# A change to a kernel

A Trainium2 kernel in raw Bass. Each change is traced through the code before it is run; then its result is given, and at the end why.

## The inputs

From the reference program:

~~~python
kernel_name = 'mk_prb_d1_jaxref_r8_8b0793'
~~~

The reference program's inputs, by name, type and shape:

~~~text
L0_attn_x: float32 [8, 512, 128]
L0_attn_Wq_down: float32 [128, 1024]
L0_attn_Wk_down: float32 [128, 1024]
L0_attn_Wv_down: float32 [128, 1024]
L0_attn_Wq_up_c: float32 [64, 4]
L0_attn_Wq_up_e: float32 [64, 4]
L0_attn_Wk_up_c: float32 [64, 4]
L0_attn_Wk_up_e: float32 [64, 4]
L0_attn_Wv_up: float32 [64, 8]
L0_attn_Wc: float32 [128, 128]
L0_ffn_Wqkv: float32 [6, 128, 3072]
L0_ffn_q_scale: float32 [6, 64]
L0_ffn_k_scale: float32 [6, 64]
L0_ffn_Wo: float32 [6, 1024, 128]
L0_ffn_ln_g: float32 [6, 128]
L0_ffn_ln_b: float32 [6, 128]
L0_ffn_W1: float32 [6, 128, 682]
L0_ffn_b1: float32 [6, 682]
L0_ffn_W2: float32 [6, 341, 128]
L0_ffn_b2: float32 [6, 128]
~~~

## The kernel

This version passes the check below. Parts that the changes do not touch are left out, as marked.

~~~python
import math
from contextlib import ExitStack
import numpy as np
import concourse.bass as bass
from concourse import mybir
F32, F32R, BF16 = mybir.dt.float32, mybir.dt.float32r, mybir.dt.bfloat16
ACT = mybir.ActivationFunctionType
ALU = mybir.AluOpType
AX = mybir.AxisListType
P = 128
B, T, C = 8, 512, 128
TT = T // P
NTOK = B * T
HEADS, DA, LAT = 16, 8, 64
DEPTH, D, WIN = 6, 64, 32
HP = HEADS // 2
INNER = HEADS * D
FF = 341
# ... lines 19 to 26 stand in the diff
    inv_freq = (f32(1.0) / np.power(f32(10000.0), half / f32(D))).astype(f32)
    t = np.arange(T, dtype=f32)
    freqs = (t[:, None] * inv_freq[None, :]).astype(f32)
    freqs = np.concatenate([freqs, freqs], -1)
    base = ((half + f32(0.4 * D)) / f32(1.4 * D)).astype(f32)
# ... lines 32 to 46 left out
    sa = np.concatenate([np.zeros((T, 4), f32), np.sin(fr) * s4], -1)
    ca, sa = np.tile(ca, (1, HEADS)).T, np.tile(sa, (1, HEADS)).T
    qs = f32(1.0 / math.sqrt(DA))
    crot = np.stack([ca * qs, sa * qs, ca, sa], 1).astype(f32)
    row, key = np.arange(P), np.arange(2 * WIN)
# ... lines 52 to 58 stand in the diff
        "c_rot": rot, "c_crot": crot, "c_lmask": lmask.astype(bf), "c_tri": tri.astype(bf),
        "c_id": np.eye(P, dtype=f32), "c_idb": np.eye(P, dtype=f32).astype(bf),
        "c_hm": (np.arange(P)[:, None] % 32 // DA == np.arange(4)[None]).astype(f32),
        "c_avg": np.full((P, P), 1.0 / C, f32),
    }
def build(nc, ins, out, layers=DEPTH):
    ctx = ExitStack()
    with ctx:
        def sb(name, shape, dt=F32):
            return ctx.enter_context(nc.sbuf_tensor("sb_" + name, [P] + shape, dt))
# ... lines 69 to 74 left out
        xT = sb("xT", [NTOK])
        ident = sb("ident", [P])
        identb = sb("identb", [P], BF16)
        lmask = sb("lmask", [2, HP * 2 * WIN], BF16)
        tri = sb("tri", [P], BF16)
# ... lines 80 to 88 stand in the diff
        lng = sb("lng", [3])
        rot = sb("rot", [TT, 2, 2, D])
        rots = sb("rots", [TT, 2, 2, D])
        qks = sb("qks", [2, 2, D])
        xs = sb("xs", [WIN + T])
        xs_hi, xs_lo = sb("xs_hi", [2, P], F32R), sb("xs_lo", [2, P], F32R)
# ... lines 95 to 100 left out
        at = [0]
        def take(*shape):
            n = int(np.prod(shape))
            v = area[:, at[0]:at[0] + n]
            at[0] += n
            if len(shape) == 1:
# ... lines 107 to 130 stand in the diff
        ea_ = take(2, (TT + 1) * TT // 2 * P)
        crot = take(4, T)
        ra, rb_ = take(T), take(T)
        yT = take(T)
        xb = take(T)
        wcomb = take(5, P)
        upq, upk, upv = take(2, 16), take(2, 16), take(2, 8)
# ... lines 138 to 155 left out
        def ea(h, qt, k0, k1):
            c0 = qt * (qt + 1) // 2 * P
            return ea_[:, h % 2, c0 + k0:c0 + k1]
        spare = sb("spare", [28])
# ... lines 160 to 174 stand in the diff
        )}
        block = ctx.enter_context(nc.Block())
        def pipeline(eng, step):
            for t in range(LAG):
# ... lines 179 to 184 left out
        def behind(t, i, part, lag):
            s = t - lag
            if (part == 0 and s < 0) or (part == 2 and s >= 2 * TT):
                return None
            return s % TT, i + s // TT
# ... lines 190 to 207 left out
        def _(sp):
# ... lines 209 to 219 left out
            sp.dma_start(wc, ins["Wc"]).then_inc(S["c_weights"], 16)
            sp.dma_start(crot, ins["c_crot"]).then_inc(S["c_weights"], 16)
            def stack(a, hg):
                need(sp, "c_score", (a - 1) * SLOTS + 16 * (hg + 1))
                for side in range(2):
                    for term in range(4):
                        part = (term // 2, term % 2)[side]
                        sp.dma_start(stacks[32 * term:32 * term + 32, side, hg, :].bitcast(F32),
                                     split_qk[32 * hg:32 * hg + 32, side, part, :].bitcast(F32)).then_inc(S[f"stack{hg}"], 16)
            for b in range(B):
                if b == 0:
                    sp.wait_ge(S["c_split"], 4)
                    for hg in range(4):
                        stack(0, hg)
                else:
                    sp.wait_ge(S["ca_sum"], b)
                    sp.dma_start(scr[b - 1], xres[:, 1, :, :]).then_inc(S["ca_out"], 16)
                    sp.wait_ge(S["ca_out"], b * 16)
                sp.dma_start(xres[:, 0, :, :], xd[b]).then_inc(S["res_in"], 16)
                if b < B - 1:
                    sp.wait_ge(S["c_split"], 4 * (b + 2))
                    for hg in range(4):
                        stack(b + 1, hg)
# ... lines 243 to 256 stand in the diff
                if l == 0:
                    sp.wait_ge(S["ca_sum"], B)
                    sp.dma_start(scr[B - 1], xres[:, 1, :, :]).then_inc(S["ca_out"], 16)
                sp.wait_ge(S["mx"], l * B)
                for j, name in enumerate(("ln_g", "ln_b", "b2")):
                    sp.dma_start(lng[:, j:j + 1], ins[name][l]).then_inc(S["w_loaded2"], 16)
# ... lines 263 to 268 stand in the diff
                    sp.dma_start(w2[0:fn, j, :], ins["W2"][l][f0:f0 + fn, :]).then_inc(S["w2_loaded"], 16)
            sp.dma_start(final[:, 0, :, :, :], scratch.rearrange("b t p c -> p b t c")).then_inc(S["f_in"], 16)
            for b in range(B):
                sp.wait_ge(S["f_sum"], b + 1)
                sp.dma_start(od[b], final[:, 1, b, :, :]).then_inc(S["f_out"], 16)
            sp.wait_ge(S["f_out"], B * 16)
        @block.tensor
        def _(pe):
            def mm(o, a, b, start=True, stop=True):
                return nc.tensor.matmul(o, a, b, start=start, stop=stop, skip_group_check=True)
            def split3(o, a_hi, a_lo, b_hi, b_lo):
                mm(o, a_hi, b_hi, True, False)
                mm(o, a_hi, b_lo, False, False)
                return mm(o, a_lo, b_hi, False, True)
            pe.wait_ge(S["const"], 7 * 16)
            for b in range(B):
                if b == 4:
                    pe.wait_ge(S["c_weights"], 8 * 16)
# ... lines 287 to 350 left out
            with pe.Fori(0, layers) as l:
                def mean(b):
# ... lines 353 to 355 left out
                    mm(ps[b % 4][:, :], avg[:, :], lx[:, b, :]).then_inc(S["lmean"], 1)
                def variance(b):
# ... lines 358 to 360 left out
                    mm(ps[4 + b % 4][:, :], avg[:, :], lx[:, b, :]).then_inc(S["lvar"], 1)
                pe.wait_ge(S["gelu"], l * (3 * B))
# ... lines 363 to 381 stand in the diff
                        tt, bt = v
# ... lines 383 to 424 stand in the diff
                            return
# ... lines 426 to 478 stand in the diff
                        pe.wait_ge(S["ev"], (l + 1) * (16 * B))
                        pe.wait_ge(S["sub"], (l + 1) * (8 * B))
                        for b in range(4):
                            mean(b)
                    for wp in range(2):
                        project(2 * wp)
                        turn_qk(2 * wp)
# ... lines 486 to 497 stand in the diff
                        pe.wait_ge(S["xupd"], (l + 1) * (2 * B))
                    variance(b)
# ... lines 500 to 502 left out
                def down(n, e):
                    pe.wait_ge(S["ul"], n * 3 + 3)
                    pe.wait_ge(S["mx"], n - 1 if e else n)
# ... lines 506 to 545 left out
        def _(act):
            def copy(o, i):
                return nc.scalar.activation(o, i, ACT.Copy)
# ... lines 549 to 571 left out
            for i in range(2):
                act.wait_ge(S["wcomb_mm"], i + 1)
                src = ps[4 + i][:, 0:256].rearrange("p (h s d) -> p h s d", h=HEADS, s=2)
# ... lines 575 to 579 left out
            def causal_slot(n, b, part):
# ... lines 581 to 596 left out
                if (n == 15 and part) or n == SLOTS + 15:
                    after = b if n < SLOTS else b + 1
                    act.wait_ge(S["c_pv"], after * HEADS)
                    need(act, "ca_mm", after - 1)
                    copy(yT, ps[4][:, :]).then_inc(S["yT_ready"], 1)
                if n == 15:
                    act.wait_ge(S["v_mm"], b + 1)
                    act.wait_ge(S["v16_zero"], 1)
                    copy(v16.rearrange("p k (h x) -> p k h x", x=P + DA)[:, :, :, 0:DA],
# ... lines 606 to 615 stand in the diff
                def heads_of_tokens(tt, bt):
                    g = (l * B + bt) * 4 + tt
                    act.wait_ge(S["xs_part"], g + 1)
                    c0 = WIN + tt * P
                    copy(xs_hi[:, tt % 2, :], xs[:, c0:c0 + P]).then_inc(S["xs_high"], 1)
                def square_tokens(b):
                    act.wait_ge(S["ldif"], l * B + b + 1)
                    nc.scalar.activation(lx[:, b, :], ld[:, b, :], ACT.Square).then_inc(S["lsq"], 1)
                nc.scalar.preload_act_table_set("natural_log_exp_and_others")
# ... lines 625 to 636 stand in the diff
                        tt, bt = v
                        g = g_of(bt) * 16 + (4 * tt + c)
                        act.wait_ge(S["proj"], g + 1)
                        act.wait_ge(S["ssq_raw"], g)
                        nc.scalar.activation(sqb[:, c % 2, :], pj[c % 2][:, :], ACT.Square).then_inc(S["sq"], 1)
                    def norms(half):
# ... lines 643 to 653 left out
                        act.wait_ge(S["qn"], (g_of(bt) * 16 + 4 * tt + 2 * half))
                        nc.scalar.activation(rn[:, tt % 2, half, :], lnb[:, tt % 2, half, :], ACT.Exp, scale=-0.5)\
                            .then_inc(S["rn"], 1)
                    def turned_qk(c):
                        if not (v := behind(t, i, part, 1)):
                            return
                        tt, bt = v
                        act.wait_ge(S["tr"], g_of(bt) * 16 + (4 * tt + c) + 4)
                        if part == 0 and t == 1:
# ... lines 663 to 676 stand in the diff
                            return
                        tt, bt = v
                        act.wait_ge(S["sub"], g_of(bt) * 8 + 2 * tt + wp + 1)
                        nc.scalar.activation(dd[:, wp, :], dd[:, wp, :], ACT.Exp).then_inc(S["exp"], 1)
                    def turned_p(wp):
                        if not (v := behind(t, i, part, 3)):
                            return
# ... lines 684 to 724 stand in the diff
                heads_of_tokens(0, 0)
                pipeline(act, step)
# ... lines 727 to 731 left out
                for b in range(4):
                    inverse_deviation(b)
                    square_tokens(b + 4)
                    if b == 1:
                        act.wait_ge(S["w1_loaded"], (l + 1) * 16)
                        act.wait_ge(S["mx"], l * B)
                        copy(w1_hi[:, :], w1).then_inc(S["w_split_a"], 1)
                for b in range(4, B):
                    inverse_deviation(b)
                act.wait_ge(S["w_loaded2"], (l + 1) * (9 * 16))
                act.wait_ge(S["w2_loaded"], (l + 1) * (3 * 16))
# ... lines 743 to 775 left out
        def _(dve):
            tt_, ts_ = nc.vector.tensor_tensor, nc.vector.tensor_scalar
            def bc(v, shape, axis):
                return v.unsqueeze(axis).to_broadcast(shape)
            nc.vector.memset(eps[:, :], 1e-5).then_inc(S["eps_set"], 1)
# ... lines 781 to 783 left out
            for name, n in (("sq", 1), ("rotd", 1), ("ssq_raw", 1), ("add", 1), ("tr", 3), ("score", 2), ("yy", 2),
                            ("pt", 2), ("qn", 6), ("ln_part", 3), ("pn", 1), ("oo", 1)):
# ... lines 786 to 792 stand in the diff
                    m = ts_(xtok[:, i, :], xtok[:, i, :], lnm[:, i:i + 1], lnr[:, i:i + 1], ALU.add, ALU.mult)
                m.then_inc(S["ln0_x"], 1)
            for q in range(4):
                tiles = slice(8 * q, 8 * q + 8)
# ... lines 797 to 799 left out
                ts_(lnm[:, tiles], lnm[:, tiles], -1.0 / C, None, ALU.mult).then_inc(S["ln0_mean"], 1)
# ... lines 801 to 804 left out
            dve.wait_ge(S["c_weights"], 8 * 16)
            dve.wait_ge(S["const"], 7 * 16)
            def tokens(a):
                need(dve, "v_mm", a)
                nc.vector.tensor_copy(xb, xT[:, bass.ds(a * T, T)]).then_inc(S["xb_ready"], 1)
            def rope(a, side, stage):
                if stage == 0:
# ... lines 812 to 814 left out
                    tt_(ra, ps[5][:, :], crot[:, 2 * side, :], ALU.mult).then_inc(S["c_rope_part"], 1)
# ... lines 816 to 859 left out
                        rope(b + 1, n // 10 - 2, n % 10 - 2)
            causal(dve, causal_slot)
# ... lines 862 to 872 stand in the diff
                m.then_inc(S["rots_ready"], 1)
                dve.wait_ge(S["rots_ready"], l + 1)
            prepare_weights(0)
            with dve.Fori(0, layers) as l:
                def deviation(b):
                    dve.wait_ge(S["lmean"], l * B + b + 1)
                    dve.wait_ge(S["lx"], l * B + b + 1)
                    tt_(ld[:, b, :], lx[:, b, :], ps[b % 4][:, :], ALU.subtract).then_inc(S["ldif"], 1)
# ... lines 881 to 892 stand in the diff
                    nc.vector.tensor_copy(xs[64:128, c0 + late:c0 + P], xT[64:128, bass.ds(base - 1 + late, P - late)])\
                        .then_inc(S["xs_part"], 1)
                def rests_of_tile(tt, bt):
                    g = (l * B + bt) * 4 + tt
                    c0 = WIN + tt * P
                    dve.wait_ge(S["xs_high"], g + 1)
                    tt_(xs_lo[:, tt % 2, :], xs[:, c0:c0 + P], xs_hi[:, tt % 2, :].bitcast(F32), ALU.subtract)\
                        .then_inc(S["xs_ready"], 1)
                def step(t, i, part):
                    def g_of(bt):
# ... lines 903 to 909 stand in the diff
                        tt, bt = v
                        g = g_of(bt) * 16 + (4 * tt + c)
# ... lines 912 to 914 left out
                        src = bc(pj[c % 2][:, :].rearrange("p (h d) -> p h d", h=8), [P, 2, 8, D], 1)
                        tt_(t12[:, c % 2, :, :].rearrange("p u (h d) -> p u h d", h=8), src,
                            bc(rots[:, tt, s, :, :], [P, 2, 8, D], 2), ALU.mult).then_inc(S["rotd"], 1)
                    def square_sums(c):
# ... lines 919 to 924 left out
                        if c % 2 == 0:
                            dve.wait_ge(S["ln_part"], g_of(bt) * 8 + 2 * tt + half)
# ... lines 927 to 929 left out
                    def shift(wp):
# ... lines 931 to 933 left out
                        m_ = g_of(bt) * 8 + 2 * tt + wp
                        dve.wait_ge(S["score"], m_ + 3)
                        s3 = sbank[:, :].rearrange("p (h k) -> p h k", h=HP)
                        nc.vector.tensor_reduce(smax[:, wp, :], s3, AX.X, ALU.max).then_inc(S["smax"], 1)
                        dve.wait_ge(S["smax"], m_ + 1)
                        dve.wait_ge(S["pt"], m_ + 1)
                        tt_(dd[:, wp, :].rearrange("p (h k) -> p h k", h=HP), s3,
                            bc(smax[:, wp, :], [P, HP, 64], 2), ALU.subtract).then_inc(S["sub"], 1)
                    def sums(lag, wp):
# ... lines 943 to 945 left out
                        m_ = g_of(bt) * 8 + 2 * tt + wp
                        dve.wait_ge(S["exp"], m_ + 1)
                        d3 = dd[:, wp, :].rearrange("p (h k) -> p h k", h=HP)
                        nc.vector.tensor_reduce(ssum[:, wp, :], d3, AX.X, ALU.add).then_inc(S["ssum"], 1)
                        dve.wait_ge(S["ssum"], m_ + 1)
# ... lines 951 to 957 stand in the diff
                            for b in range(B - 1):
                                shift_tokens(b)
                    def update():
                        v = behind(t, i, part, LAG)
# ... lines 962 to 964 left out
                        hf = tt // 2
                        dve.wait_ge(S["oo"], g_of(bt) * 2 + hf + 2)
                        dst = xT[:, bass.ds(bt * T + hf * 256, 256)]
                        tt_(dst, mbank[:, 0:256], dst, ALU.add).then_inc(S["xupd"], 1)
# ... lines 969 to 975 stand in the diff
                        sums(3 - wp, 1 - wp)
                        rotate(2 * wp)
                        rotate(2 * wp + 1)
                        shift(wp)
# ... lines 980 to 993 stand in the diff
                    dve.wait_ge(S["lmul"], l * B + b + 1)
                    ts_(xn_all[:, b * T:(b + 1) * T], lrs[:, b, :], lng[:, 0:1], lng[:, 1:2], ALU.mult, ALU.add)\
                        .then_inc(S["xn"], 1)
                dve.wait_ge(S["xupd"], (l + 1) * (2 * B))
                shift_tokens(B - 1)
                dve.wait_ge(S["w_loaded2"], (l + 1) * (9 * 16))
                deviation(4)
                for b in range(B):
# ... lines 1002 to 1004 left out
                    if b == B - 5:
                        for e in range(2):
                            src = xn_all[:, e * T:(e + 1) * T]
                            dve.wait_ge(S["xn"], l * B + e + 1)
                            nc.vector.tensor_copy(mlp_hi[:, e, :], src).then_inc(S["mhi"], 1)
                            dve.wait_ge(S["mhi"], l * B + e + 1)
                            tt_(mlp_lo[:, e, :], src, mlp_hi[:, e, :].bitcast(F32), ALU.subtract).then_inc(S["mlo"], 1)
                    if b == 2:
                        dve.wait_ge(S["w_split_a"], 2 * l + 1)
                        tt_(w1_lo[:, :], w1, w1_hi[:, :].bitcast(F32), ALU.subtract).then_inc(S["w_split_a"], 1)
# ... lines 1015 to 1018 left out
                def split_tokens(n, first, e):
                    dve.wait_ge(S["aa"], (n - 1) * 3)
                    src = xn_all[:, bass.ds(first * T, T)]
# ... lines 1022 to 1057 left out
        def _(pool):
            pt_ = nc.gpsimd.tensor_tensor
            pool.wait_ge(S["xT_ready"], B)
            nc.gpsimd.memset(v16.rearrange("p a b -> p (a b)"), 0.0).then_inc(S["v16_zero"], 1)
            def mask_q(b, h):
                pool.wait_ge(S[f"stack{h // 4}"], (b + 1) * (8 * 16))
# ... lines 1064 to 1066 left out
            pool.wait_ge(S["const"], 7 * 16)
            for h in range(HEADS):
                mask_q(0, h)
            with pool.Fori(1, B) as b:
                for h in range(HEADS):
# ... lines 1072 to 1078 stand in the diff
                    def g_of(bt):
                        return l * B + bt
                    def add(c):
                        if not (v := behind(t, i, part, 0)):
# ... lines 1083 to 1085 left out
                        pool.wait_ge(S["qn"], g + 5)
# ... lines 1087 to 1091 left out
                    def scale(lag, c):
# ... lines 1093 to 1097 left out
                        pool.wait_ge(S["rn"], g_of(bt) * 8 + (2 * tt + half + 1))
# ... lines 1099 to 1103 left out
                    def normalise(lag, wp):
# ... lines 1105 to 1107 left out
                        m_ = g_of(bt) * 8 + 2 * tt + wp
# ... lines 1109 to 1129 left out
def kernel(L0_attn_x, L0_attn_Wq_down, L0_attn_Wk_down, L0_attn_Wv_down, L0_attn_Wq_up_c, L0_attn_Wq_up_e,
# ... lines 1131 to 1137 left out
    def two_heads(parts):
        n = sum(p.shape[1] for p in parts)
        o = np.zeros((P, 2, n), f32)
        o[0:LAT, 0], o[LAT:P, 1] = np.concatenate(parts, 1), np.concatenate(parts, 1)
        return o
    swap4, zero4 = [1, 0, 3, 2], np.zeros((LAT, 4), f32)
# ... lines 1144 to 1158 stand in the diff
    }
    arrays = {k: np.ascontiguousarray(v) for k, v in arrays.items()}
    nc = bacc.Bacc("TRN2", target_bir_lowering=False, num_devices=1)
    ins = {k: nc.dram_tensor("in_" + k, v.shape, mybir.dt.from_np(v.dtype), kind="ExternalInput").ap()
# ... lines 1163 to 1167 left out
~~~

## The check

Each version is built for the chip and then run in the instruction-level simulator with its race detector on. The run must end, and the outputs must be finite and agree with the reference within bounds. A version can fail by a data race, a semaphore race, a deadlock, NaN or inf, wrong values, a read of memory that it has not written, or a refusal by the build. The simulator fills memory that was never written with NaN and refuses most reads of bytes that still belong to an earlier tile.

## Change 1, to the kernel above

~~~diff
--- before.py
+++ after.py
@@ -19,8 +19,8 @@
 FCH = [(0, 128), (128, 128), (256, FF - 256)]
 MASKED = -1.0e30
 AREA = 25856
-OUT_PARTS = (((6, 3), (5, 1)), ((5, 2), (4, 0)))
-LAG = 6
+OUT_PARTS = ((5, 1), (4, 0))
+LAG = 5
 def shape_constants():
     f32 = np.float32
     half = np.arange(0, D, 2, dtype=f32)
@@ -52,7 +52,7 @@
     q = row % WIN
     ok = (key[None] >= q[:, None]) & (key[None] <= q[:, None] + WIN)
     first = ok & (key[None] >= WIN)
-    lmask = np.stack([np.tile(np.where(np.concatenate([m, ok], 1), 0.0, MASKED), (1, HP // 2)) for m in (first, ok)], 1)
+    lmask = np.stack([np.tile(np.where(np.concatenate([m, ok, ok, ok], 1), 0.0, MASKED), (1, 2)) for m in (first, ok)], 1)
     tri = np.where(np.arange(P)[None] <= np.arange(P)[:, None], 0.0, MASKED)
     bf = mybir.dt.np(BF16)
     return {
@@ -80,9 +80,8 @@
         hm = sb("hm", [4])
         avg = sb("avg", [P])
         eps, guard = sb("eps", [1]), sb("guard", [2])
-        wqk_hi, wqk_lo = sb("wqk_hi", [2 * INNER], F32R), sb("wqk_lo", [2 * INNER], F32R)
-        wo_bd = sb("wo_bd", [HP, 2, C])
-        wvo = sb("wvo", [HEADS, C])
+        wqkv_hi, wqkv_lo = sb("wqkv_hi", [3 * INNER], F32R), sb("wqkv_lo", [3 * INNER], F32R)
+        wo = sb("wo", [HP, C])
         w1_hi, w1_lo = sb("w1_hi", [2 * FF], F32R), sb("w1_lo", [2 * FF], F32R)
         w2_hi, w2_lo = sb("w2_hi", [3, C], F32R), sb("w2_lo", [3, C], F32R)
         b1 = sb("b1", [6])
@@ -107,24 +106,25 @@
                 return v
             names = " ".join("abcde"[:len(shape)])
             return v.rearrange(f"p ({names}) -> p {names}", **dict(zip("abcde", shape)))
-        ysb = take(2, 8, HEADS * WIN)
-        sqb, t12 = take(2, 512), take(2, 2, 512)
-        qsum, qn = take(2, 512), take(4, 512)
-        dd, pT = take(2, 512), take(2, 512)
-        xw = take(TT, 2, C)
-        qbd = take(2, HP, 4, 2, WIN)
+        sqb, t12, qsum = take(2, 512), take(2, 2, 512), take(2, 512)
+        ysb = take(2, 4, HP * 2 * WIN)
+        qn, dd, pT = take(4, 512), take(2, 512), take(2, 512)
+        vt = take(TT, INNER)
+        qT = take(2, HP, P)
+        at_kept = at[0]
+        vsh = take(2, INNER)
         kT = take(HP, WIN + T)
         assert at[0] <= AREA
         at[0] = 0
         xn_all = take(NTOK)
-        wqk_raw, wv_raw = take(2 * INNER), take(HP, C)
+        wqkv_raw = take(3 * INNER)
         w1, w2 = take(2 * FF), take(3, C)
         at_ln = at[0]
         ld, lrs = take(B, T), take(B, T)
         at[0] = at_ln
         gg = take(2, 3, 512)
         uu = take(2, 3, 512)
-        assert at[0] <= AREA - 4096 - HP * (WIN + T)
+        assert max(at[0], at_ln + 2 * NTOK) <= at_kept
         at[0] = 0
         v16 = take(TT, HEADS * (P + DA))
         ptA = take(4, TT, T)
@@ -160,15 +160,15 @@
         ps = [ctx.enter_context(nc.psum_tensor(f"bank{i}", [P, 512], F32)) for i in range(8)]
         pj, rbank, sbank, tbank, ybank, mbank = ps[0:2], ps[2], ps[3], ps[4], ps[5:7], ps[7]
         S = {n: sem(n) for n in (
-            "const", "xload0", "xload1", "xload2", "xload3", "c_weights", "eps_set", "v16_zero", "wo_zero", "w_loaded", "w_loaded2", "w1_loaded", "w2_loaded",
+            "const", "xload0", "xload1", "xload2", "xload3", "c_weights", "eps_set", "v16_zero", "w_loaded", "w_loaded2", "w1_loaded", "w2_loaded",
             "wcomb_mm", "wcomb_ready",
             "ln0_mean", "ln0_sq", "ln0_rstd", "ln0_x", "xn_tr", "xT_ready", "xs_zero",
             "xb_ready", "c_proj", "c_rope", "c_rope_part", "v_mm", "v_ready", "qm_ready", "c_score", "c_max",
             "c_exp", "c_split", "stack0", "stack1", "stack2", "stack3", "c_rec", "c_p", "c_tr", "c_ptev", "c_pv", "yT_ready", "ca_mm", "res_in", "ca_sum", "ca_out",
-            "kT_zero", "w_split", "w_split_h", "w_split_a", "rots_ready", "wvo_mm", "wvo_ready", "xs_part", "xs_high", "xs_ready",
+            "kT_zero", "w_split", "w_split_h", "w_split_a", "rots_ready", "xs_part", "xs_high", "xs_ready",
             "proj", "sq", "rotd", "ssq", "ssq_raw", "guard_set", "ln_part", "rn", "add", "qn", "tr", "ev", "score",
             "smax", "sub", "exp", "ssum", "srec", "pn", "pt", "ptev", "yy", "yev0", "yev1",
-            "xwt", "xwev", "oo", "xupd",
+            "vproj", "vev", "vshift", "oo", "xupd",
             "lx", "lx_zero", "lmean", "ldif", "lsq", "lvar", "lln", "lrs", "lmul", "xn", "mhi", "mlo", "gate", "gelu", "aa",
             "uu", "uh", "ul", "w2_split", "down", "mx",
             "f_in", "f_tr", "f_sum", "f_out",
@@ -243,14 +243,10 @@
             for l in range(layers + 1):
                 source = min(l, layers - 1)
                 sp.wait_ge(S["c_pv"], B * HEADS)
-                sp.wait_ge(S["wo_zero"], 1)
                 sp.wait_ge(S["xupd"], l * (2 * B))
-                sp.wait_ge(S["w_split"], l * 8)
-                sp.wait_ge(S["wvo_mm"], l * 4)
-                sp.dma_start(wqk_raw, ins["Wqkv"][source][:, 0:2 * INNER]).then_inc(S["w_loaded"], 16)
-                sp.dma_start(wv_raw, ins["WvT"][source]).then_inc(S["w_loaded"], 16)
-                sp.dma_start(wo_bd[0:64, :, 0, :], ins["Wo"][source][0]).then_inc(S["w_loaded"], 16)
-                sp.dma_start(wo_bd[64:128, :, 1, :], ins["Wo"][source][1]).then_inc(S["w_loaded"], 16)
+                sp.wait_ge(S["w_split"], l * 12)
+                sp.dma_start(wqkv_raw, ins["Wqkv"][source]).then_inc(S["w_loaded"], 16)
+                sp.dma_start(wo[:, :, :], ins["Wo"][source]).then_inc(S["w_loaded"], 16)
                 sp.dma_start(qks[:, :, :, :], ins["qks"][source].unsqueeze(0).to_broadcast([P, 2, 2, D])).then_inc(S["w_loaded"], 16)
                 if l == layers:
                     break
@@ -263,6 +259,12 @@
                 for j, (f0, fn) in enumerate(FCH):
                     sp.dma_start(b1[0:fn, j:j + 1], ins["b1"][l][f0:f0 + fn, :]).then_inc(S["w_loaded2"], 16)
                     sp.dma_start(b1[0:fn, 3 + j:4 + j], ins["b1"][l][FF + f0:FF + f0 + fn, :]).then_inc(S["w_loaded2"], 16)
+                for g in range(l * B * TT, (l + 1) * B * TT):
+                    tt = g % TT
+                    sp.wait_ge(S["vev"], g * 2 + 2)
+                    sp.wait_ge(S["yy"], g + 1)
+                    sp.dma_start(vsh[32:128, tt % 2, :], vt[0:96, tt, :]).then_inc(S["vshift"], 16)
+                    sp.dma_start(vsh[0:32, tt % 2, :], vt[96:128, max(tt - 1, 0), :]).then_inc(S["vshift"], 16)
                 sp.wait_ge(S["xupd"], (l + 1) * (2 * B))
                 sp.dma_start(w1, ins["W1"][l]).then_inc(S["w1_loaded"], 16)
                 for j, (f0, fn) in enumerate(FCH):
@@ -363,19 +365,6 @@
                 def step(t, i, part):
                     def g_of(bt):
                         return l * B + bt
-                    def join_weights():
-                        if part or t >= 4:
-                            return
-                        if t == 0:
-                            pe.wait_ge(S["wo_zero"], 1)
-                            pe.wait_ge(S["mx"], l * B)
-                        pe.wait_ge(S["w_loaded"], (l + 1) * (5 * 16))
-                        pe.wait_ge(S["wvo_ready"], 4 * l + t)
-                        for j in range(2):
-                            hp = 2 * t + j
-                            m = mm(mbank[:, j * 256:(j + 1) * 256], wv_raw[:, hp, :],
-                                   wo_bd[:, hp, :, :].rearrange("p a b -> p (a b)"))
-                        m.then_inc(S["wvo_mm"], 1)
                     def project(c):
                         if not (v := behind(t, i, part, 0)):
                             return
@@ -383,42 +372,51 @@
                         if c == 0:
                             pe.wait_ge(S["xs_ready"], g_of(bt) * 4 + tt + 1)
                         if part == 0 and t == 0:
-                            pe.wait_ge(S["w_split"], 8 * l + 2 * c + 2)
+                            pe.wait_ge(S["w_split"], 12 * l + 2 * c + 2)
                         g = g_of(bt) * 16 + (4 * tt + c)
                         pe.wait_ge(S["sq"], g)
                         pe.wait_ge(S["rotd"], g)
                         w = slice(c * 512, (c + 1) * 512)
-                        split3(pj[c % 2][:, :], xs_hi[:, tt % 2, :], xs_lo[:, tt % 2, :], wqk_hi[:, w], wqk_lo[:, w])\
+                        split3(pj[c % 2][:, :], xs_hi[:, tt % 2, :], xs_lo[:, tt % 2, :], wqkv_hi[:, w], wqkv_lo[:, w])\
                             .then_inc(S["proj"], 1)
+                    def project_values(wp):
+                        if not (v := behind(t, i, part, 0)):
+                            return
+                        tt, bt = v
+                        if part == 0 and t == 0:
+                            pe.wait_ge(S["w_split"], 12 * l + 2 * (4 + wp) + 2)
+                        pe.wait_ge(S["ptev"], g_of(i) * 8 + (2 * (t - 3) + wp + 1 if t >= 3 else 0))
+                        w = slice(2 * INNER + wp * 512, 2 * INNER + (wp + 1) * 512)
+                        split3(tbank[:, :], xs_hi[:, tt % 2, :], xs_lo[:, tt % 2, :], wqkv_hi[:, w], wqkv_lo[:, w])\
+                            .then_inc(S["vproj"], 1)
                     def turn_qk(c):
                         if not (v := behind(t, i, part, 1)):
                             return
                         tt, bt = v
                         g = g_of(bt) * 16 + (4 * tt + c)
                         pe.wait_ge(S["qn"], g + 7)
-                        if c == 1:
-                            pe.wait_ge(S["xwev"], g_of(bt) * 4 + tt + 1)
-                        else:
-                            pe.wait_ge(S["ev"], g)
+                        pe.wait_ge(S["ev"], g)
                         for j in range(4):
                             m = nc.tensor.transpose(rbank[:, j * P:(j + 1) * P], qn[:, c, j * P:(j + 1) * P],
                                                     ident[:, :])
                         m.then_inc(S["tr"], 1)
-                    def score(wp):
+                    def score(h2):
                         if not (v := behind(t, i, part, 2)):
                             return
                         tt, bt = v
                         pe.wait_ge(S["ev"], g_of(bt) * 16 + 4 * tt + 4)
-                        pe.wait_ge(S["sub"], g_of(bt) * 8 + 2 * tt + wp)
-                        first = tt == 0 and wp == 0
-                        mm(sbank[:, :], identb[:, :], lmask[:, 0 if first else 1, :], True, False)
-                        for g in range(HP):
-                            for x in range(2):
-                                hp, w = 2 * (g // 2) + x, wp + 2 * (g % 2)
+                        pe.wait_ge(S["sub"], g_of(bt) * 8 + 2 * tt + h2)
+                        r = slice(64 * h2, 64 * h2 + 64)
+                        mm(sbank[:, :], identb[:, :], lmask[:, 0 if tt == 0 else 1, :], True, False)
+                        for a in range(4):
+                            for w2_ in range(2):
+                                w = a % 2 + 2 * w2_
                                 k0 = tt * P + w * WIN
-                                m = mm(sbank[64 * x:64 * x + 64, g * 64:(g + 1) * 64],
-                                       qbd[:, tt % 2, hp, w, :, :].rearrange("p a b -> p (a b)"),
-                                       kT[:, hp, k0:k0 + 2 * WIN], False, x == 1 and g == HP - 1)
+                                for cg in range(4):
+                                    hp = 4 * (a // 2) + cg
+                                    m = mm(sbank[32 * cg:32 * cg + 32, (2 * a + w2_) * 64:(2 * a + w2_) * 64 + 64],
+                                           qT[r, tt % 2, hp, w * WIN:(w + 1) * WIN], kT[r, hp, k0:k0 + 2 * WIN],
+                                           False, a == 3 and w2_ == 1)
                         m.then_inc(S["score"], 1)
                     def turn_p(wp):
                         if not (v := behind(t, i, part, 3)):
@@ -426,53 +424,54 @@
                         tt, bt = v
                         m_ = g_of(bt) * 8 + 2 * tt + wp
                         pe.wait_ge(S["pn"], m_ + 2)
-                        pe.wait_ge(S["ptev"], m_)
+                        values = min(t, 2 * TT) * 2 + (wp if t < 2 * TT else 0) if part == 2 else 2 * t + wp
+                        pe.wait_ge(S["vev"], g_of(i) * 8 + values)
                         for j in range(4):
                             m = nc.tensor.transpose(tbank[:, j * P:(j + 1) * P], dd[:, wp, j * P:(j + 1) * P],
                                                     ident[:, :])
                         m.then_inc(S["pt"], 1)
-                    def weigh(lag, wp):
-                        if not (v := behind(t, i, part, lag)):
-                            return
-                        tt, bt = v
-                        m_ = g_of(bt) * 8 + 2 * tt + wp
-                        pe.wait_ge(S["ptev"], m_ + 1)
-                        pe.wait_ge(S["xwev"], g_of(bt) * 4 + tt + 1)
-                        pe.wait_ge(S["yev0"], m_)
-                        pe.wait_ge(S["yev1"], m_)
-                        for part_ in range(2):
-                            cols = slice(256 * part_, 256 * part_ + 256)
-                            for w2_ in range(2):
-                                keys = slice(64 * w2_, 64 * w2_ + 64)
-                                m = mm(ybank[w2_][:, cols], xw[keys, tt, wp, :], pT[keys, wp, cols])
-                                if part_:
-                                    m.then_inc(S["yy"], 1)
-                    def windows():
-                        if not (v := behind(t, i, part, 1)):
+                    def weigh():
+                        if not (v := behind(t, i, part, 3)):
                             return
                         tt, bt = v
                         g = g_of(bt) * 4 + tt
-                        pe.wait_ge(S["ev"], g * 4 + 1)
-                        for wp in range(2):
-                            m = nc.tensor.transpose(rbank[:, wp * P:(wp + 1) * P], xs[:, tt * P + wp * WIN:(tt + 1) * P + wp * WIN],
-                                                    ident[:, :])
-                        m.then_inc(S["xwt"], 1)
+                        pe.wait_ge(S["vshift"], g * 32 + 32)
+                        pe.wait_ge(S["ptev"], g * 2 + 2)
+                        pe.wait_ge(S["yev0"], g)
+                        pe.wait_ge(S["yev1"], g)
+                        for a in range(4):
+                            values = vt[:, tt, :] if a % 2 else vsh[:, tt % 2, :]
+                            for cg in range(4):
+                                hp = 4 * (a // 2) + cg
+                                for w2_ in range(2):
+                                    keys = slice(64 * w2_, 64 * w2_ + 64)
+                                    for h2 in range(2):
+                                        h = 2 * hp + h2
+                                        if h == 0 and a == 0 and w2_ == 0:
+                                            mm(ybank[0][:, 0:WIN], values[keys, 0:2 * D], pT[keys, 0, 0:WIN])
+                                            continue
+                                        m = mm(ybank[w2_][64 * h2:64 * h2 + 64, hp * 64 + (a % 2) * WIN:hp * 64 + (a % 2 + 1) * WIN],
+                                               values[keys, h * D:(h + 1) * D],
+                                               pT[keys, h2, a * P + cg * WIN:a * P + (cg + 1) * WIN])
+                        m.then_inc(S["yy"], 1)
                     def project_out(wp):
-                        for lag, k in OUT_PARTS[wp]:
-                            v = behind(t, i, part, lag)
-                            if not v or v[0] % 2 == 0:
-                                continue
-                            tt, bt = v
-                            hf = tt // 2
-                            if k == 0:
-                                pe.wait_ge(S["yev0"], g_of(bt) * 8 + 2 * tt + 2)
-                                pe.wait_ge(S["yev1"], g_of(bt) * 8 + 2 * tt + 2)
-                                pe.wait_ge(S["xupd"], g_of(bt) * 2 + hf)
-                            for h in range(4 * k, 4 * k + 4):
-                                m = mm(mbank[:, 0:256], wvo[:, h, :], ysb[:, hf, :, h * WIN:(h + 1) * WIN],
-                                       h == 0, h == HEADS - 1)
-                            if k == 3:
-                                m.then_inc(S["oo"], 1)
+                        lag, k = OUT_PARTS[wp]
+                        v = behind(t, i, part, lag)
+                        if not v or v[0] % 2 == 0:
+                            return
+                        tt, bt = v
+                        hf = tt // 2
+                        if k == 0:
+                            if part == 0:
+                                pe.wait_ge(S["w_loaded"], (l + 1) * (3 * 16))
+                            pe.wait_ge(S["yev0"], g_of(bt) * 4 + tt + 1)
+                            pe.wait_ge(S["yev1"], g_of(bt) * 4 + tt + 1)
+                            pe.wait_ge(S["xupd"], g_of(bt) * 2 + hf)
+                        for hp in range(4 * k, 4 * k + 4):
+                            m = mm(mbank[:, 0:256], wo[:, hp, :], ysb[:, hf, :, hp * 64:(hp + 1) * 64],
+                                   hp == 0, hp == HP - 1)
+                        if k == 1:
+                            m.then_inc(S["oo"], 1)
                     if part == 2 and t == LAG + 2 * TT - 1:
                         pe.wait_ge(S["rotd"], (l + 1) * (16 * B) + 1)
                         pe.wait_ge(S["sq"], (l + 1) * (16 * B) + 1)
@@ -486,12 +485,11 @@
                         turn_p(wp)
                         project(2 * wp + 1)
                         score(wp)
-                        if wp == 0:
-                            windows()
-                        weigh(4 - wp, 1 - wp)
+                        project_values(wp)
+                        if wp == 1:
+                            weigh()
                         turn_qk(2 * wp + 1)
                         project_out(wp)
-                    join_weights()
                 pipeline(pe, step)
                 for b in range(4):
                     if b == 3:
@@ -606,10 +604,10 @@
                          ps[5][:, :].rearrange("p (k h d) -> p k h d", k=TT, h=HEADS)).then_inc(S["v_ready"], 1)
             causal(act, causal_slot)
             def heads_of_weights(l):
-                act.wait_ge(S["w_loaded"], (l + 1) * (5 * 16))
-                for c in range(4):
+                act.wait_ge(S["w_loaded"], (l + 1) * (3 * 16))
+                for c in range(6):
                     w = slice(c * 512, (c + 1) * 512)
-                    copy(wqk_hi[:, w], wqk_raw[:, w]).then_inc(S["w_split_h"], 1)
+                    copy(wqkv_hi[:, w], wqkv_raw[:, w]).then_inc(S["w_split_h"], 1)
             heads_of_weights(0)
             act.wait_ge(S["guard_set"], 1)
             with act.Fori(0, layers) as l:
@@ -625,12 +623,6 @@
                 def step(t, i, part):
                     def g_of(bt):
                         return l * B + bt
-                    def joined_weights():
-                        if part or t >= 4:
-                            return
-                        act.wait_ge(S["wvo_mm"], 4 * l + t + 1)
-                        copy(wvo[:, 4 * t:4 * t + 4, :], mbank[:, :].rearrange("p (a b) -> p a b", a=4))\
-                            .then_inc(S["wvo_ready"], 1)
                     def square(c):
                         if not (v := behind(t, i, part, 0)):
                             return
@@ -663,14 +655,11 @@
                             act.wait_ge(S["kT_zero"], 1)
                         if c == 0:
                             act.wait_ge(S["score"], (g_of(bt) * 4 + tt) * 2)
-                        src = rbank[:, :].rearrange("p (j w q) -> p j w q", j=4, w=4)
                         if c < 2:
-                            for h2 in range(2):
-                                r = slice(64 * h2, 64 * h2 + 64)
-                                m = copy(qbd[r, tt % 2, 4 * c:4 * c + 4, :, h2, :], src[r])
+                            o = qT[:, tt % 2, 4 * c:4 * c + 4, :]
                         else:
-                            m = copy(kT[:, 4 * (c - 2):4 * (c - 2) + 4, WIN + tt * P:WIN + (tt + 1) * P],
-                                     rbank[:, :].rearrange("p (j q) -> p j q", j=4))
+                            o = kT[:, 4 * (c - 2):4 * (c - 2) + 4, WIN + tt * P:WIN + (tt + 1) * P]
+                        m = copy(o, rbank[:, :].rearrange("p (j q) -> p j q", j=4))
                         m.then_inc(S["ev"], 1)
                     def exp(wp):
                         if not (v := behind(t, i, part, 2)):
@@ -684,41 +673,39 @@
                         tt, bt = v
                         m_ = g_of(bt) * 8 + 2 * tt + wp
                         act.wait_ge(S["pt"], m_ + 3)
-                        act.wait_ge(S["yy"], m_ * 2)
+                        act.wait_ge(S["yy"], g_of(bt) * 4 + tt + 2)
                         copy(pT[:, wp, :], tbank[:, :]).then_inc(S["ptev"], 1)
-                    def weighed(lag, wp):
-                        if not (v := behind(t, i, part, lag)):
-                            return
-                        tt, bt = v
-                        m_ = g_of(bt) * 8 + 2 * tt + wp
-                        act.wait_ge(S["yy"], m_ * 2 + 3)
+                    def projected_values(wp):
+                        if not (v := behind(t, i, part, 0)):
+                            return
+                        tt, bt = v
+                        g = g_of(bt) * 4 + tt
+                        act.wait_ge(S["vproj"], g * 2 + wp + 1)
+                        if not (part == 0 and t < 3):
+                            act.wait_ge(S["vshift"], g * 32 - 64)
+                            act.wait_ge(S["yy"], g - 1)
+                        copy(vt[:, tt, wp * 512:(wp + 1) * 512], tbank[:, :]).then_inc(S["vev"], 1)
+                    def weighed():
+                        if not (v := behind(t, i, part, 4)):
+                            return
+                        tt, bt = v
+                        act.wait_ge(S["yy"], g_of(bt) * 4 + tt + 3)
                         act.wait_ge(S["oo"], g_of(bt) * 2 + tt // 2)
-                        copy(ysb[:, tt // 2, 4 * (tt % 2) + wp, :], ybank[0][:, :]).then_inc(S["yev0"], 1)
-                        act.wait_ge(S["yy"], m_ * 2 + 4)
-                        copy(ysb[:, tt // 2, 4 * (tt % 2) + wp + 2, :], ybank[1][:, :]).then_inc(S["yev1"], 1)
-                    def windows():
-                        if not (v := behind(t, i, part, 1)):
-                            return
-                        tt, bt = v
-                        g = g_of(bt) * 4 + tt
-                        act.wait_ge(S["xwt"], g + 1)
-                        if not (part == 0 and t - 1 < TT):
-                            act.wait_ge(S["yy"], g * 4 - 10)
-                        copy(xw[:, tt, :, :], rbank[:, 0:256].rearrange("p (w c) -> p w c", w=2)).then_inc(S["xwev"], 1)
+                        copy(ysb[:, tt // 2, 2 * (tt % 2), :], ybank[0][:, :]).then_inc(S["yev0"], 1)
+                        copy(ysb[:, tt // 2, 2 * (tt % 2) + 1, :], ybank[1][:, :]).then_inc(S["yev1"], 1)
                     for wp in range(2):
                         square(2 * wp)
                         turned_qk(2 * wp)
                         turned_p(wp)
                         square(2 * wp + 1)
                         if wp == 0:
-                            windows()
+                            weighed()
                         elif v := behind(t, i, part, -1):
                             heads_of_tokens(*v)
-                        weighed(4 - wp, 1 - wp)
+                        projected_values(wp)
                         turned_qk(2 * wp + 1)
                         exp(wp)
                         norms(wp)
-                    joined_weights()
                     if part == 2 and t == LAG + 2 * TT - 1:
                         for b in range(4):
                             square_tokens(b)
@@ -786,7 +773,6 @@
                 for _ in range(n):
                     c = next(column)
                     nc.vector.memset(spare[:, c:c + 1], 0.0).then_inc(S[name], 1)
-            nc.vector.memset(wo_bd[:, :, :, :], 0.0).then_inc(S["wo_zero"], 1)
             def normalise_tokens(q):
                 dve.wait_ge(S["ln0_rstd"], 2 * q + 2)
                 for i in range(8 * q, 8 * q + 8):
@@ -862,11 +848,11 @@
             dve.wait_ge(S["ca_sum"], B)
             nc.vector.memset(xs[:, 0:WIN + 1], 0.0).then_inc(S["xs_zero"], 1)
             def prepare_weights(l):
-                dve.wait_ge(S["w_loaded"], (l + 1) * (5 * 16))
-                for c in range(4):
+                dve.wait_ge(S["w_loaded"], (l + 1) * (3 * 16))
+                for c in range(6):
                     w = slice(c * 512, (c + 1) * 512)
-                    dve.wait_ge(S["w_split_h"], 4 * l + c + 1)
-                    tt_(wqk_lo[:, w], wqk_raw[:, w], wqk_hi[:, w].bitcast(F32), ALU.subtract).then_inc(S["w_split"], 2)
+                    dve.wait_ge(S["w_split_h"], 6 * l + c + 1)
+                    tt_(wqkv_lo[:, w], wqkv_raw[:, w], wqkv_hi[:, w].bitcast(F32), ALU.subtract).then_inc(S["w_split"], 2)
                 for s in range(2):
                     for u in range(2):
                         m = tt_(rots[:, :, s, u, :], rot[:, :, s, u, :], bc(qks[:, s, u, :], [P, TT, D], 1), ALU.mult)
@@ -881,12 +867,11 @@
                 def shift_tokens(b):
                     nc.vector.tensor_copy(lx[0:64, b, :], xT[0:64, b * T:(b + 1) * T])
                     nc.vector.tensor_copy(lx[64:128, b, 1:T], xT[64:128, b * T:(b + 1) * T - 1]).then_inc(S["lx"], 1)
-                def load_tile(tt, bt, first, again):
+                def load_tile(tt, bt, first):
                     g = (l * B + bt) * 4 + tt
                     if not first:
                         dve.wait_ge(S["proj"], g * 4 - 4)
-                        if again:
-                            dve.wait_ge(S["xwt"], g - 2)
+                        dve.wait_ge(S["vproj"], g * 2 - 2)
                     c0, base = WIN + tt * P, bt * T + tt * P
                     late = 1 if tt == 0 else 0
                     nc.vector.tensor_copy(xs[0:64, c0:c0 + P], xT[0:64, bass.ds(base, P)])
@@ -903,7 +888,7 @@
                         return l * B + bt
                     def load_next():
                         if v := behind(t, i, part, -1):
-                            load_tile(*v, part == 0 and t + 1 < 2, not (part == 0 and t + 1 < TT))
+                            load_tile(*v, part == 0 and t + 1 < 2)
                     def rotate(c):
                         if not (v := behind(t, i, part, 0)):
                             return
@@ -951,7 +936,7 @@
                         nc.vector.reciprocal(srec[:, wp, :], ssum[:, wp, :]).then_inc(S["srec"], 1)
                     def shift_early():
                         if part == 2 and t == LAG + 2 * TT - 2:
-                            dve.wait_ge(S["oo"], (l + 1) * (2 * B))
+                            dve.wait_ge(S["qn"], (l + 1) * (16 * B) + 6)
                             dve.wait_ge(S["xupd"], (l + 1) * (2 * B) - 2)
                             nc.vector.memset(lx[64:128, :, 0:1], 0.0).then_inc(S["lx_zero"], 1)
                             dve.wait_ge(S["lx_zero"], l + 1)
@@ -969,7 +954,7 @@
                     if part == 2 and t == LAG + 2 * TT - 1:
                         dve.wait_ge(S["pt"], (l + 1) * (8 * B) + 2)
                         dve.wait_ge(S["tr"], (l + 1) * (16 * B) + 3)
-                        dve.wait_ge(S["xwev"], (l + 1) * (4 * B))
+                        dve.wait_ge(S["yy"], (l + 1) * (4 * B) + 2)
                         for b in range(4):
                             deviation(b)
                     for wp in range(2):
@@ -980,14 +965,15 @@
                         square_sums(2 * wp)
                         square_sums(2 * wp + 1)
                         if wp == 0:
+                            load_next()
+                        else:
                             update()
-                            load_next()
-                        elif v := behind(t, i, part, -1):
-                            rests_of_tile(*v)
+                            if v := behind(t, i, part, -1):
+                                rests_of_tile(*v)
                     shift_early()
                 dve.wait_ge(S["mx"], l * B)
                 dve.wait_ge(S["xs_zero"], 1)
-                load_tile(0, 0, True, False)
+                load_tile(0, 0, True)
                 rests_of_tile(0, 0)
                 pipeline(dve, step)
                 def gain(b):
@@ -1072,7 +1058,6 @@
                     mask_q(b, h)
             pool.wait_ge(S["ca_out"], B * 16)
             pool.wait_ge(S["wcomb_ready"], 5)
-            nc.gpsimd.memset(qbd.rearrange("p a b c d e -> p (a b c d e)"), 0.0)
             nc.gpsimd.memset(kT[:, :, 0:WIN], 0.0).then_inc(S["kT_zero"], 1)
             with pool.Fori(0, layers) as l:
                 def step(t, i, part):
@@ -1144,15 +1129,14 @@
     qc, qe, kc, ke, vu = (np.asarray(a) for a in (L0_attn_Wq_up_c, L0_attn_Wq_up_e, L0_attn_Wk_up_c, L0_attn_Wk_up_e,
                                                   L0_attn_Wv_up))
     W, W1, W2 = np.asarray(L0_ffn_Wqkv), np.asarray(L0_ffn_W1), np.asarray(L0_ffn_W2)
-    Wo = np.asarray(L0_ffn_Wo).reshape(DEPTH, HP, 2, D, C).transpose(0, 2, 3, 1, 4)
-    WvT = W[:, :, 2 * INNER:].transpose(0, 2, 1).reshape(DEPTH, HP, P, C).transpose(0, 2, 1, 3)
+    Wo = np.asarray(L0_ffn_Wo).reshape(DEPTH, HP, P, C).transpose(0, 2, 1, 3)
     qs, ks = np.asarray(L0_ffn_q_scale), np.asarray(L0_ffn_k_scale)
     half = D // 2
     qks = np.stack([np.stack([s, s], 1) for s in (qs, ks)], 1)
     arrays = {
         "x": L0_attn_x, "wqdT": turned(L0_attn_Wq_down), "wkdT": turned(L0_attn_Wk_down), "wvdT": turned(L0_attn_Wv_down),
         "upq": two_heads([qc, qe, zero4, qe[:, swap4]]), "upk": two_heads([kc, ke, zero4, ke[:, swap4]]),
-        "upv": two_heads([vu]), "Wc": L0_attn_Wc, "Wqkv": W, "WvT": WvT, "Wo": Wo, "qks": qks,
+        "upv": two_heads([vu]), "Wc": L0_attn_Wc, "Wqkv": W, "Wo": Wo, "qks": qks,
         "ln_g": np.asarray(L0_ffn_ln_g)[:, :, None], "ln_b": np.asarray(L0_ffn_ln_b)[:, :, None],
         "b2": np.asarray(L0_ffn_b2)[:, :, None], "W1": W1, "b1": np.asarray(L0_ffn_b1)[:, :, None], "W2": W2,
         **shape_constants(),
~~~

### Trace

1. Hunks in order.
- Constants: `OUT_PARTS` loses lags, `LAG` 6→5; `lmask` columns changed.
- SBUF: `wqkv_hi/lo` [3*INNER] and `wo` [HP, C] replace `wqk_*`, `wo_bd`, `wvo`. The area gains `vt`, `vsh`, `qT` and loses `xw`, `qbd`; `ysb` is reshaped.
- Semaphores: `vproj`, `vev`, `vshift` added; `wo_zero`, `wvo_*`, `xwt`, `xwev` removed.
- SP: three weight DMAs per layer, plus a per-tile loop of two SBUF→SBUF DMAs into `vsh`.
- PE: `join_weights` and `windows` removed; `project_values` (`tbank`) added; `score`, `weigh`, `project_out` rewritten.
- ACT: six weight heads, plain `qT` evacuation, `projected_values`, new `weighed`.
- DVE: six splits, `vproj` in `load_tile`, new waits in `shift_early` and at the last step.
- Pool: `qbd` memset removed. Host: `Wo` relaid, `WvT` dropped.

2. Space, in fp32 columns. `sqb`+`t12`+`qsum` = 4096; `ysb` 4096 → 8192; `qn`, `dd`, `pT` → 12288; `vt` 4096 → 16384; `qT` 2048 → 18432 (`at_kept`); `vsh` 2048 → 20480; `kT` 8*544 = 4352 → 24832, under AREA 25856. Second view: 4096 + 3072 + 682 + 384 = 8234 (`at_ln`), plus 8192 = 16426, under 18432. Both asserts hold.

3. Does the mask fit the score layout? `sbank` column block `2a+w2_` holds window `a%2 + 2*w2_`: blocks 0..3 are windows 0, 2, 1, 3, then the same again. `[m, ok, ok, ok]` tiled twice is 512 wide and puts the first-window mask at blocks 0 and 4. It matches. Rows are `32*cg+q`, and `q = row % WIN` agrees.

4. Score operands: `qT[r,...]` and `kT[r,...]` share partitions 64*h2. Outputs start at 0/32/64/96, positions the Trainium skill's TensorE page allows for column tiles. One `score(h2)` uses one row half after the mask matmul, and the next waits for `sub`. Closed.

5. Do the values in `weigh` match the windows? `vsh[32:128]=vt[0:96]` and `vsh[0:32]` is the end of the previous tile, so `vsh` partition p is token p-32. Window 0 takes `vsh[0:64]`, window 2 `vsh[64:128]`, windows 1 and 3 the halves of `vt`. For tt=0 the first 32 rows are finite rows of the same tile, and the mask sends their weights to zero. The transpose of block a puts keys at `64*w2_` and queries at `a*P+cg*32`, as `pT` is read. The two row halves go to different banks through `ybank[w2_]`. The h=0 special case writes partitions 64..127 too, but h=1 then overwrites these columns on the same queue. Values are right.

6. Output: `ysb` slot `2*(tt%2)+w2_`, inner `(a%2)*32`, flattens over two tiles to 256 tokens in order. `wo[:, hp, :]` has two heads of 64 rows, as the `Wo` transpose gives. K=128, N=256. Closed.

7. Weights: three DMAs give 48 per layer, matching `(l+1)*(3*16)`. Six splits of 2 give 12 per layer, matching `l*12` and `12*l + 2*(4+wp)+2`. `wo` is overwritten only after `xupd >= l*16`, which follows every `oo`. `wqkv_raw` lies under `ysb`, but the first `yy` follows `project_values(1)`, which waits for all six splits. Closed.

8. `tbank` sharing. PE step t, wp=0 runs `turn_p`, then `project_values`. The latter waits for `ptev` of tile t-3, written by `turned_p` earlier in the same ACT step. `turn_p` waits for `vev` = 2t+wp, all earlier value copies; in part 2 it saturates at 16. No cycle appears: ACT `weighed` (lag 4) needs the `weigh` of the preceding PE step.

9. `vsh` reuse. SP waits `yy >= g+1`, and `yy` starts at 2 from the spare memsets, so tiles through g-2 are weighed. Slot g%2 last held tile g-2. Closed for the read side.

10. Who meets the `vshift` waits? SP writes, for each g, `...then_inc(S["vshift"], 16)` twice, on one semaphore for the whole stream. PE waits `vshift, g*32 + 32`. First trips:
- g=0: `vev >= 2`, `yy >= 1`, the latter true from the start. Two DMAs issue.
- g=1: `vev >= 4`, `yy >= 2`, also true from the start. Two more issue.
- g=2: `yy >= 3`, so it must follow `weigh` of tile 0.

`weigh` of tile 0 comes at step 3 and waits for 32. By then all four DMAs for g=0 and g=1 may be in flight. Does anything make SP see g=0 land before g=1 issues? SP has no wait on `vshift`.

11. Could another engine carry that order through `vev`? The value copies for t=0,1,2 skip it through `if not (part == 0 and t < 3)`. At t=3 ACT waits `g*32 - 64` = 32, after DMA 1 may have issued. So no.

12. A middle trip: g=10 needs `yy >= 11`, meaning tiles through 8 are weighed, whose wait was 9*32 = 288. g=11 needs `yy >= 12`, tiles through 9, whose wait was 320: data through tile 9. Tile 10's DMAs need not have landed when tile 11's issue. The wait of tile 10 is 352, and increments of tile 11 can fill it.

13. Does queue order rescue it? All are SP DMAs. The Trainium skill's DMA page says completion is not FIFO per issuing engine and warns that with two DMAs in flight on one semaphore a cumulative wait can pass before the earlier one has landed. The pairs have 96 and 32 partitions, so both use 16 engines that finish independently. The value 32 can therefore contain increments of tile 1 while part of tile 0 is missing.

14. Consequence: PE may read `vsh` before it is filled. ACT's `vshift, g*32 - 64`, which guards the rewrite of `vt[:, tt, :]`, is equally loose: at g=4 it wants 64, with tiles 0..2 possibly issued.

15. Remaining places. The last DVE step waits `yy >= (l+1)*32+2`, so `pT` and `vt` are no longer read by PE before `ld` lands on them. `load_tile` waits for `proj` and `vproj` of tile g-2, matching two `xs_hi` slots. `qT` slot reuse: `score >= 2g` with initial 2 means tile g-2 is scored. `update` waits for `oo` at lag 5, the step of the k=1 part. These hold.

16. Weighing: layouts, counts, space and bank sharing close. One fault stands, on the printed lines: the running `vshift` waits can be met by increments of two tiles' DMAs, from the very first `weigh`. The semaphore fault is met before any stale read it permits. The remaining doubt is whether the detector treats DMAs of one queue as ordered. The forecast is a semaphore race on `vshift`.

Verdict before the run: it fails with a semaphore race (chance of passing: 27 in 100).

### Result

The version failed with a data race.

~~~text
PsumBankConflict: PSUM bank conflict (core 0): PE WRITE(bank4) and the earlier Activation READ(bank4) both use PSUM bank 4, partitions 0-31, and nothing orders them: the earlier instruction is Activation instruction #1103 and engine PE is only synchronized with Activation instructions through #1102.
Prior Instruction I-7976 : ACT Activation wait:S[s_vproj]>=R[Activation_tmp_7973] out=[dt.float32@sb_area_set+12288:[[25856, 128], [1, 512]]] in=[dt.float32@bank4_set:[[512, 128], [1, 512]], 0, 1, 0] func=ActivationFunctionType.Copy  update:S[s_vev]++1
Current Instruction I-3425 :  PE Matmult wait:S[s_ptev]>=R[PE_tmp_3395] out=[dt.float32@bank4_set:[[512, 128], [1, 512]]] in=[dt.float32r@sb_wqkv_hi_set+2560:[[3072, 128], [1, 512]], dt.float32r@sb_xs_hi_set:[[256, 128], [1, 128]]] start_tensor_calc=True stop_tensor_calc=False tile_size=(128, 128) tile_position=(0, 0) 
~~~

## Trying a fix

The PE write uses `wqkv_hi` at offset 2560 = 2*1024 + 512 with `xs_hi` slot 0: `project_values(1)` of tile 0. The Activation read of bank 4 writes area offset 12288, `vt[:, 0, 0:512]`: the value copy for `wp` 0. Only `turn_p` waits for `vev`, and at t < 3 `behind(t, i, part, 3)` makes it return first; the `ptev` wait then asks only for earlier layers. Adding `project_values` on `tbank` set this off. The write itself must wait for all earlier value copies, 8 per batch, 2 per tile, plus `wp`. That covers every step, so the wait belongs there. Steps 10 to 13 also name a real fault: `vshift` counts DMAs of two tiles in flight. Each `vsh` slot needs its own semaphore.

~~~diff
--- before.py
+++ after.py
@@ -169,5 +169,5 @@
             "proj", "sq", "rotd", "ssq", "ssq_raw", "guard_set", "ln_part", "rn", "add", "qn", "tr", "ev", "score",
             "smax", "sub", "exp", "ssum", "srec", "pn", "pt", "ptev", "yy", "yev0", "yev1",
-            "vproj", "vev", "vshift", "oo", "xupd",
+            "vproj", "vev", "vshift0", "vshift1", "oo", "xupd",
             "lx", "lx_zero", "lmean", "ldif", "lsq", "lvar", "lln", "lrs", "lmul", "xn", "mhi", "mlo", "gate", "gelu", "aa",
             "uu", "uh", "ul", "w2_split", "down", "mx",
@@ -264,6 +264,6 @@
                     sp.wait_ge(S["vev"], g * 2 + 2)
                     sp.wait_ge(S["yy"], g + 1)
-                    sp.dma_start(vsh[32:128, tt % 2, :], vt[0:96, tt, :]).then_inc(S["vshift"], 16)
-                    sp.dma_start(vsh[0:32, tt % 2, :], vt[96:128, max(tt - 1, 0), :]).then_inc(S["vshift"], 16)
+                    sp.dma_start(vsh[32:128, tt % 2, :], vt[0:96, tt, :]).then_inc(S[f"vshift{tt % 2}"], 16)
+                    sp.dma_start(vsh[0:32, tt % 2, :], vt[96:128, max(tt - 1, 0), :]).then_inc(S[f"vshift{tt % 2}"], 16)
                 sp.wait_ge(S["xupd"], (l + 1) * (2 * B))
                 sp.dma_start(w1, ins["W1"][l]).then_inc(S["w1_loaded"], 16)
@@ -387,4 +387,5 @@
                             pe.wait_ge(S["w_split"], 12 * l + 2 * (4 + wp) + 2)
                         pe.wait_ge(S["ptev"], g_of(i) * 8 + (2 * (t - 3) + wp + 1 if t >= 3 else 0))
+                        pe.wait_ge(S["vev"], g_of(bt) * 8 + (2 * tt + wp))
                         w = slice(2 * INNER + wp * 512, 2 * INNER + (wp + 1) * 512)
                         split3(tbank[:, :], xs_hi[:, tt % 2, :], xs_lo[:, tt % 2, :], wqkv_hi[:, w], wqkv_lo[:, w])\
@@ -436,5 +437,5 @@
                         tt, bt = v
                         g = g_of(bt) * 4 + tt
-                        pe.wait_ge(S["vshift"], g * 32 + 32)
+                        pe.wait_ge(S[f"vshift{tt % 2}"], g_of(bt) * 64 + (32 * (tt // 2) + 32))
                         pe.wait_ge(S["ptev"], g * 2 + 2)
                         pe.wait_ge(S["yev0"], g)
@@ -683,5 +684,5 @@
                         act.wait_ge(S["vproj"], g * 2 + wp + 1)
                         if not (part == 0 and t < 3):
-                            act.wait_ge(S["vshift"], g * 32 - 64)
+                            act.wait_ge(S[f"vshift{(tt + 1) % 2}"], g_of(bt) * 64 + 32 * ((tt - 1) // 2))
                             act.wait_ge(S["yy"], g - 1)
                         copy(vt[:, tt, wp * 512:(wp + 1) * 512], tbank[:, :]).then_inc(S["vev"], 1)
~~~

The new `vev` wait orders each value projection after the previous value copy out of `tbank`; those copies need only earlier PE work, so no cycle appears. Per-slot counts are 64 per batch. SP issues tile g only after `weigh` of tile g-2, which waited for that slot's count. ACT waits for tile g-3, whose slot's next increments follow `weigh` of tile g-3. The main risk is another ordering fault in rewritten or left-out code, hidden so far by the early stop. Chance of passing: 72 in 100.

The patched version failed with a data race.

~~~text
PsumBankConflict: PSUM bank conflict (core 0): PE WRITE(bank4) and the earlier Activation READ(bank4) both use PSUM bank 4, partitions 0-31, and nothing orders them: the earlier instruction is Activation instruction #1824 and engine PE is only synchronized with Activation instructions through #1823. Two engines may not access one 2048-byte PSUM bank within the same 32-partition quadrant at the same time, reads included and whether or not their bytes overlap (here partitions 0-127 on Activation and 0-127 on PE): the bank is one single-ported RAM per partition and the hardware does not arbitrate. On trn2 the NEFF runs to completion and NRT reports TRAINIUM_NC_ERROR_TYPE_PSUM_COLLISION (NRT_EXEC_COMPLETED_WITH_ERR, code 1004), a colliding read can return corrupted data and a colliding Activation or DVE write is mostly dropped; measured for every pairing of a PE write, an Activation read or write and a DVE read or write in one block, clean across quadrants and across banks. Order the two with a semaphore wait, or put them on different banks. (neuron-cc's scheduler fences such pairs, in a
~~~

### A second try, on top of the first

The first fault is gone: its cause was right, but the repair fell short for the same bank. The message is cut before it prints the instructions. It pairs a PE write of bank 4 with Activation read #1824, 721 Activation instructions after #1103, so likely near the end of the first layer's pipeline. There `project_values` returns early at t >= 8 of part 2, because `behind(t, i, part, 0)` is None, and its `ptev` wait goes with it. At t = 8, `turn_p(0)` writes `tbank`, `turned_p(0)` reads it, and `turn_p(1)` overwrites it with only the `pn` and saturated `vev` waits. Change 1 removed `pe.wait_ge(S["ptev"], m_)` from `turn_p`. That wait must return: the writer needs both earlier kinds of reader, `vev` and `ptev`, as `project_values` now has.

~~~diff
--- before.py
+++ after.py
@@ -426,4 +426,5 @@
                         m_ = g_of(bt) * 8 + 2 * tt + wp
                         pe.wait_ge(S["pn"], m_ + 2)
+                        pe.wait_ge(S["ptev"], m_)
                         values = min(t, 2 * TT) * 2 + (wp if t < 2 * TT else 0) if part == 2 else 2 * t + wp
                         pe.wait_ge(S["vev"], g_of(i) * 8 + values)
~~~

With `m_` counting two copies per tile, the wait asks for every earlier `turned_p`, so each writer of `tbank` in the pipeline follows both kinds of copy. The `turned_p` copies themselves wait only for earlier transposes and weighings, so no deadlock is expected. The `variance` write of bank 4 likely follows ACT's squares, which come later than the copies. What remains is a fault at the layer boundary or in later layers that the stop has hidden. Chance of passing: 84 in 100.

The patched version passed the check.

The run confirms, in the simulator and not on a chip, that both `tbank` holes are closed. The added `vev` and `ptev` waits cure them and add no order in the steady steps, where later copies already imply both waits. The `vshift0`/`vshift1` hunks were not tested alone. Corrections: "Only `turn_p` waits for `vev`" holds for PE; SP waits too. Not "At t = 8": `turn_qk(2)` orders that step. "Only earlier PE work" omits SP's DMAs.

## Why change 1 failed

The rule comes from the message, and the Trainium skill's PSUM page agrees: two engines on one bank and quadrant collide, nothing arbitrates, and readers mostly get wrong data. If the two accesses overlap, a chip run is harmed. Before the change, only `turn_p` among the printed pipeline lines wrote `tbank`, and it waited for every earlier `turned_p` copy.

The second fault falls under the same rule, one step later than the try puts it. At t = 8, `turn_qk(2)` precedes `turn_p(1)` and waits for the `ev` of `turned_qk(1)`, which ACT issues after `turned_p(0)`. At t = 9, `behind(t, i, part, 1)` is None as well, so that order is gone and `turn_p(1)` can overtake the copy. t = 10 is open in the same way. The second message is cut before it names its instructions, so these steps are inferred from the printed lines. A write to a bank and quadrant that another engine reads needs an order after every kind of reader in each step in which it runs, whichever neighbours have already returned.

The trace in hindsight. Step 8 went wrong. It says `turn_p` waits for `vev` = 2t+wp, "all earlier value copies", and that `project_values` waits for tile t-3. It took the steady state and never ran t = 0, 1, 2, where one wait is never reached and the other asks for nothing new. The printed `if t >= 3 else 0` shows it. Step 16 repeated that bank sharing closes.

Step 8 also passed the saturating `vev` in part 2 without asking what keeps `turn_p(1)` behind `turned_p(0)` once the values have ended. The second run met a bank 4 conflict, and it went away when the `ptev` wait at `m_` came back.

The `vshift` fault of steps 10 to 14 is real by the DMA page's one-semaphore-per-slot warning, but no run showed it: the first run stopped at t = 0, and the first try already split the semaphore. Step 16 ranked this fault first although the bank conflict comes before the first `weigh`.

To carry over. When a new producer joins a shared PSUM bank in a software pipeline, test its reuse wait in the fill and drain steps, where an early return skips the neighbour's wait or a conditional count falls to nothing.
